# A change to a kernel

A Trainium2 kernel in raw Bass. Each change is traced through the code before it is run; then its result is given, and at the end why.

## The inputs

From the reference program:

~~~python
kernel_name = 'mk_recurrent_d1_jaxref_r8_216fce'
_drawn_inputs = setup_inputs
def setup_inputs(seed: int=0):
    np.random.seed(seed)
    _w = jnp.asarray
    def _L0_attn_setup():
        import jax, jax.numpy as jnp
        import numpy as np
        B, T, C, H = (2, 256, 256, 16)
        HD = C // H
        BASE = 10000.0
        def _rope_tables(seq_len, d):
            p = jnp.arange(d // 2, dtype=jnp.float32)
            theta = jnp.power(BASE, -2.0 ** p / d)
            pos = jnp.arange(1, seq_len + 1, dtype=jnp.float32)[:, None]
            c = pos * theta
            ang = jnp.concatenate([c, c], axis=-1)
            return (jnp.cos(ang), jnp.sin(ang))
        def _rope(x):
            d = x.shape[-1]
            cos, sin = _rope_tables(x.shape[-2], d)
            half = d // 2
            x_rot = jnp.concatenate([-x[..., half:], x[..., :half]], axis=-1)
            return x * cos + x_rot * sin
        key = jax.random.key(seed)
        k1, k2, k3 = jax.random.split(key, 3)
        x = jax.random.normal(k1, (B, T, C), dtype=jnp.float32)
        Wqkv = jax.random.normal(k2, (3 * C, C), dtype=jnp.float32) * 0.02
        bqkv = jnp.zeros((3 * C,), dtype=jnp.float32)
        Wo = jax.random.normal(k3, (C, C), dtype=jnp.float32) * 0.02
        bo = jnp.zeros((C,), dtype=jnp.float32)
        return {'x': x, 'Wqkv': Wqkv, 'bqkv': bqkv, 'Wo': Wo, 'bo': bo}
    _L0_attn_in = _L0_attn_setup()
    def _L0_ffn_setup():
        import math
        import jax, jax.numpy as jnp
        import numpy as np
        DIM = 256
        RANK = 8
        B, T = (4, 512)
        def _orthogonal(key, n):
            a = jax.random.normal(key, (n, n), dtype=jnp.float32)
            q, r = jnp.linalg.qr(a)
            q = q * jnp.sign(jnp.diagonal(r))[None, :]
            return q
        key = jax.random.key(seed)
        kx, kf = jax.random.split(key)
        x = jax.random.normal(kx, (B, T, DIM), dtype=jnp.float32)
        fkeys = jax.random.split(kf, RANK)
        factors = jnp.stack([_orthogonal(fkeys[r], DIM) * (r + 1) ** (-0.5) for r in range(RANK)])
        bias = jnp.zeros((DIM,), dtype=jnp.float32)
        return {'x': x, 'factors': factors, 'bias': bias}
    _L0_ffn_in = _L0_ffn_setup()
    _d = {'L0_attn_x': _L0_attn_in['x'], 'L0_attn_Wqkv': _L0_attn_in['Wqkv'], 'L0_attn_bqkv': _L0_attn_in['bqkv'], 'L0_attn_Wo': _L0_attn_in['Wo'], 'L0_attn_bo': _L0_attn_in['bo'], 'L0_ffn_factors': _L0_ffn_in['factors'], 'L0_ffn_bias': _L0_ffn_in['bias']}
    _x0 = _d['L0_attn_x']
    _d['L0_attn_x'] = jax.random.normal(jax.random.fold_in(jax.random.key(seed), 1), (4, 512, 256), dtype=_x0.dtype)
    del _x0
    return _d
def setup_inputs(seed=0):
    import zlib
    import numpy as np
    out = dict(_drawn_inputs(seed))
    spreads = {'L0_attn_bqkv': (0.0, 0.754), 'L0_attn_bo': (0.0, 0.397), 'L0_ffn_bias': (0.0, 0.8)}
    factors = {'L0_attn_Wqkv': 8.0, 'L0_attn_Wo': 4.974}
    for name, (base, spread) in spreads.items():
        noise = np.random.default_rng([zlib.crc32(name.encode()), seed]).standard_normal(out[name].shape)
        drawn = base * np.exp(spread * noise) if base else spread * noise
        out[name] = jnp.asarray(drawn.astype(out[name].dtype))
    for name, factor in factors.items():
        out[name] = (out[name] * factor).astype(out[name].dtype)
    return out
~~~

## The kernel

This version passes the check below.

~~~python
from contextlib import ExitStack
import numpy as np
import concourse.bass as bass
from concourse import mybir
ALU = mybir.AluOpType
ACT = mybir.ActivationFunctionType
AX_X = mybir.AxisListType.X
F32 = mybir.dt.float32
F32R = mybir.dt.float32r
BF16 = mybir.dt.bfloat16
P = 128
B, T, C = 4, 512, 256
H, HD = 16, 16
HALF = HD // 2
RANK = 8
QT = T // P
KC = C // P
Q_PARTS = (0, 0, 1, 1, 0, 2)
K_PARTS = (0, 1, 0, 1, 2, 0)
DOT_ROWS = len(Q_PARTS) * HD
SHIFT_ROWS = 2
ROWS = DOT_ROWS + SHIFT_ROWS
GROUPS = H // 4
PAIRS = H // 2
UNITS = 2
UH = H // UNITS
UR = P // UNITS
UP = PAIRS // UNITS
UG = GROUPS // UNITS
PARITIES = 2
STACKED_PARTS = (Q_PARTS, K_PARTS)
STACK_DMAS = 2 * 5
EPS = 1e-5
MASKED = -1e30
TWO_ONES = float(np.array([0x3F803F80], np.uint32).view(np.float32)[0])
SPLIT_PRODUCTS = ((0, 0), (0, 1), (1, 0))
SCORE_BANKS = 3
EXP_BANKS = 2
WORK_BANKS = 2
X_SLOTS = 3
PROB_SLOTS = 3
MAX_CHUNKS = 11
LEAD = 0.5
EXP_CHUNKS = 5
def max_chunk(group, c):
    h = 4 * group
    if c < 4:
        return 3, [h + c]
    if c < 8:
        return 2, [h + c - 4]
    if c < 10:
        return 1, [h + 2 * (c - 8), h + 2 * (c - 8) + 1]
    return 0, [h, h + 1, h + 2, h + 3]
def exp_chunk(pair, c):
    h = 2 * pair
    if c < 2:
        return [(h + c, 0, 0)]
    if c < 4:
        return [(h + c - 2, 1, 0), (h + c - 2, 3, 3 * P)]
    return [(h, 2, 0), (h + 1, 2, 2 * P)]
def prob_place(head, key_tile):
    for c in range(EXP_CHUNKS):
        for h, j, col in exp_chunk(head // 2, c):
            if (h, j) == (head, key_tile):
                return c, col
def timed(steps, start, end):
    return [(start + (end - start) * n / len(steps), step) for n, step in enumerate(steps)]
def attention_steps(b, u):
    s = []
    for pair in range(u * UP, (u + 1) * UP):
        before = (b * PAIRS + pair) // 2 - 1
        gb, g = before // GROUPS, before % GROUPS
        for c in range(EXP_CHUNKS):
            s.append(("scores", b, pair * EXP_CHUNKS + c))
            if pair % 2 == 0 and before >= 0:
                s += {1: [("values", gb, g)], 3: [("take_o", gb, g)]}.get(c, [])
            if pair % 2 == 1 and before >= 0 and c == 0:
                s.append(("turn_o", gb, g))
    return s
def plan():
    steps = []
    for b in range(B):
        at = float(UNITS * b)
        start, span = {0: (-3.2, 0.3), 1: (-1.3, 0.9), 3: (at - 2.8, 0.8)}.get(b, (at - 3.0, 0.8))
        for share, kind, i in (
                (-0.5, "stats", 0), (-0.4, "rstd", 0), (-0.1, "normalise", 0), (0.0, "turn_x", 0), (0.05, "turn_x", 1),
                (0.15, "project_qk", 0), (0.25, "project_qk", 1), (0.3, "rotate", 0), (0.45, "high", 0),
                (0.46, "project_qk", 2), (0.48, "project_qk", 3), (0.5, "rest", 0), (0.65, "middle", 0),
                (0.68, "rotate", 1), (0.7, "low", 0), (0.9, "high", 1), (0.95, "rest", 1),
                (1.1, "middle", 1), (1.15, "low", 1)):
            steps.append((start + span * share, (kind, b, i)))
        steps.append((start - 0.8 * span if b >= X_SLOTS else -9.0, ("load", b, 0)))
        steps += [(start + 1.2 * span, ("stack", b, u)) for u in range(UNITS)]
        start, span = (at - 1.35, 0.45) if b else (-2.0, 0.15)
        steps += timed([("project_vg", b, t) for t in range(QT)] + [("gate_tanh", b, 0), ("gate", b, 0)],
                       start, start + span)
        for u in range(UNITS):
            unit = at + u
            n = UG * MAX_CHUNKS
            steps += timed([("maxima", b, i) for i in range(u * n, (u + 1) * n)], unit - 1.0 - LEAD, unit - LEAD)
            steps.append((unit - LEAD + 0.02, ("shift", b, u)))
            steps += timed(attention_steps(b, u), unit, unit + 1)
        start = at + UNITS + 0.4
        steps += timed([("turn_y", b, 0), ("turn_y", b, 1), ("project_o", b, 0), ("project_o", b, 1)],
                       start, start + 0.2)
    end = UNITS * B
    g = GROUPS - 1
    steps += timed([("values", B - 1, g), ("take_o", B - 1, g), ("turn_o", B - 1, g)], end, end + 0.1)
    return [step for _, step in sorted(steps, key=lambda s: s[0])]
WORK_KINDS = ("turn_x", "project_qk", "project_vg", "shift", "turn_o", "turn_y", "project_o")
def block_kernel(nc, x, wqk, bqk, wv, wo, factors, bias_rows, cos, sin, out):
    steps = plan()
    seen, nth, work_order = {}, {}, []
    for step in steps:
        seen[step[0]] = seen.get(step[0], 0) + 1
        nth[step] = seen[step[0]]
        if step[0] in WORK_KINDS:
            work_order.append(step)
    work_use = {step: n for n, step in enumerate(work_order)}
    def count(kind, b, i=0):
        return nth[(kind, b, i)]
    with ExitStack() as ctx:
        def sb(name, shape, dt=F32):
            return ctx.enter_context(nc.sbuf_tensor(name, shape, dt))
        def bank(name):
            return ctx.enter_context(nc.psum_tensor(name, [P, 512], F32))
        def sem(name):
            return ctx.enter_context(nc.semaphore(name))
        ident = sb("ident", [P, P])
        ident_bf = sb("ident_bf", [P, P], BF16)
        later_k = sb("later_k", [P, P], BF16)
        later_q = sb("later_q", [P, P], BF16)
        cos_t = sb("cos_t", [P, T])
        sin_t = sb("sin_t", [P, T])
        wqk_sb = sb("wqk_sb", [P, 2, KC, 4 * P], F32R)
        bqk_sb = sb("bqk_sb", [P, 4])
        wvg_sb = sb("wvg_sb", [P, 2, KC, 2 * C], F32R)
        wo_sb = sb("wo_sb", [P, 2, KC, C], F32R)
        bias_sb = sb("bias_sb", [P, 3 * C])
        xbuf = sb("xbuf", [P, X_SLOTS, QT, C])
        stats = sb("stats", [P, QT, 6])
        moments = sb("moments", [P, QT, 2])
        rstd = sb("rstd", [P, QT])
        minus_half = sb("minus_half", [P, QT])
        xn = sb("xn", [P, QT, C])
        gate_t = xn
        xnT = sb("xnT", [P, 2, KC, T], F32R)
        rotated = [sb(f"rotated_{n}", [P, 2, T]) for n in "qk"]
        by_sin = sb("by_sin", [P, 2, T])
        parts = sb("parts", [P, 2, 3, 2, T], BF16)
        qk = [[sb(f"stack_{n}{i}", [P, H, T], BF16) for n in "qk"] for i in range(2)]
        vaug = sb("vaug", [P, 2, QT, H, HD + 1])
        gate = sb("gate", [P, 2, QT, C])
        rowmax = sb("rowmax", [P, QT, H])
        shift = sb("shift", [UH, SHIFT_ROWS, T], BF16)
        probs = sb("probs", [P, PROB_SLOTS, EXP_CHUNKS, T])
        oT = sb("oT", [P, T])
        rden = sb("rden", [P, QT, 4])
        y = sb("y", [P, QT, C])
        yT = sb("yT", [P, 2, KC, T], F32R)
        result = sb("result", [P, 2, 2, C])
        stage = probs[:, :, :, :].rearrange("p a c t -> p (a c t)")
        fac_end = KC * RANK * C
        fac = stage[:, 0:fac_end].rearrange("p (k r e) -> p k r e", k=KC, r=RANK)
        raw_qk = stage[:, fac_end:fac_end + KC * 4 * P].rearrange("p (k n) -> p k n", k=KC)
        raw_v, raw_o = (stage[:, a:a + KC * C].rearrange("p (k n) -> p k n", k=KC)
                        for a in (fac_end + KC * 4 * P, fac_end + KC * (4 * P + C)))
        score_ps = [bank(f"score_ps{i}") for i in range(SCORE_BANKS)]
        exp_ps = [bank(f"exp_ps{i}") for i in range(EXP_BANKS)]
        o_ps = bank("o_ps")
        work_ps = [bank(f"work_ps{i}") for i in range(WORK_BANKS)]
        s_weights = sem("weights_loaded")
        s_vweights = sem("vg_weights_loaded")
        s_x = [sem(f"x_loaded{i}") for i in range(X_SLOTS)]
        s_consts = sem("constants_built")
        s_pool_own = sem("pool_own")
        s_dve_own = sem("dve_own")
        s_ones = sem("value_ones_set")
        s_k_ones = sem("stack_ones_set")
        s_fac = sem("factors_loaded")
        s_bias = sem("bias_loaded")
        s_factors = sem("factors_summed")
        s_split_high = sem("weights_high")
        s_split = sem("weights_split")
        s_high_x = sem("xnT_high_ready")
        s_high_y = sem("yT_high_ready")
        done_pe = {k: sem(f"pe_{k}") for k in WORK_KINDS + ("maxima", "scores", "values")}
        taken = {k: sem(f"taken_{k}") for k in WORK_KINDS + ("maxima", "scores", "take_o")}
        s_moments = sem("moments_ready")
        s_rstd = sem("rstd_ready")
        s_xn = sem("xn_ready")
        s_rotated = sem("rotated_ready")
        s_high = sem("high_ready")
        s_rest = sem("rest_ready")
        s_middle = sem("middle_ready")
        s_low = sem("low_ready")
        s_placed = [sem("high_placed"), sem("middle_placed")]
        s_stack = [[sem(f"stacked{i}_{u}") for u in range(UNITS)] for i in range(PARITIES)]
        s_shift = [[sem(f"shift_stacked{i}_{u}") for u in range(UNITS)] for i in range(PARITIES)]
        s_gate_t = sem("gate_tanh_ready")
        s_gate = sem("gate_ready")
        s_gated = sem("output_gated")
        s_result = sem("result_ready")
        s_out = [sem(f"out_stored{i}") for i in range(2)]
        x_v = x.rearrange("b (t p) c -> b p t c", p=P)
        out_v = out.rearrange("b (t p) c -> b p t c", p=P)
        def work(step):
            return work_ps[work_use[step] % WORK_BANKS]
        def wait_work_bank(pe, step):
            n = work_use[step] - WORK_BANKS
            if n >= 0:
                before = work_order[n]
                pe.wait_ge(taken[before[0]], nth[before])
        block = ctx.enter_context(nc.Block())
        @block.sync
        def _(sp):
            sp.dma_start(xbuf[:, 0], x_v[0]).then_inc(s_x[0], 16)
            sp.dma_start(raw_qk, wqk.rearrange("(k p) n -> p k n", p=P)).then_inc(s_weights, 16)
            sp.dma_start(bqk_sb[:], bqk).then_inc(s_weights, 16)
            sp.dma_start(cos_t[:], cos).then_inc(s_weights, 16)
            sp.dma_start(sin_t[:], sin).then_inc(s_weights, 16)
            sp.dma_start(raw_v, wv.rearrange("(k p) n -> p k n", p=P)).then_inc(s_vweights, 16)
            sp.dma_start(raw_o, wo.rearrange("(k p) n -> p k n", p=P)).then_inc(s_vweights, 16)
            for k in range(KC):
                sp.dma_start(fac[:, k], factors[:, k * P:(k + 1) * P, :].rearrange("r p e -> p r e")
                             ).then_inc(s_fac, 16)
            sp.dma_start(bias_sb[:], bias_rows).then_inc(s_bias, 16)
            for kind, b, i in steps:
                if kind == "load" and b > 0:
                    if b >= X_SLOTS:
                        sp.wait_ge(s_result, count("project_o", b - X_SLOTS, 1))
                    sp.dma_start(xbuf[:, b % X_SLOTS], x_v[b]).then_inc(s_x[b % X_SLOTS], 16)
                elif kind == "stack":
                    if b >= PARITIES:
                        sp.wait_ge(done_pe["scores"], count("scores", b - PARITIES, (i + 1) * UP * EXP_CHUNKS - 1))
                    kept = (("high", s_high), ("middle", s_middle), ("low", s_low))
                    stacked = s_stack[b % PARITIES][i]
                    def place(n, part):
                        name, signal = kept[part]
                        sp.wait_ge(signal, count(name, b, n))
                        row = STACKED_PARTS[n].index(part) * HD
                        for half in range(2):
                            sp.dma_start(qk[b % PARITIES][n][row + half * HALF:row + (half + 1) * HALF,
                                                             i * UH:(i + 1) * UH, :],
                                         parts[i * UR:(i + 1) * UR, n, part, half, :]
                                         ).then_inc(stacked if part == 2 else s_placed[part], 16)
                    def repeat(n, part):
                        sp.wait_ge(s_placed[part], 2 * 16 * (2 * (UNITS * b + i) + n + 1))
                        stack = qk[b % PARITIES][n][:, i * UH:(i + 1) * UH, :]
                        first, *others = (g * HD for g, held in enumerate(STACKED_PARTS[n]) if held == part)
                        for row in others:
                            sp.dma_start(stack[row:row + HD], stack[first:first + HD]).then_inc(stacked, 16)
                    place(0, 0)
                    repeat(0, 0)
                    place(0, 1)
                    place(0, 2)
                    place(1, 0)
                    repeat(0, 1)
                    place(1, 1)
                    repeat(1, 0)
                    place(1, 2)
                    repeat(1, 1)
                elif kind == "project_o":
                    n = count(kind, b, i)
                    sp.wait_ge(s_result, n)
                    sp.dma_start(out_v[b, :, 2 * i:2 * i + 2, :], result[:, i]).then_inc(s_out[i], 16)
            for i in range(2):
                sp.wait_ge(s_out[i], 16 * B)
        products = [(k, parts_of) for k in range(KC) for parts_of in SPLIT_PRODUCTS]
        @block.tensor
        def _(pe):
            for step in steps:
                kind, b, i = step
                if kind in WORK_KINDS:
                    wait_work_bank(pe, step)
                    ps = work(step)
                if kind == "turn_x":
                    if b == 0 and i == 0:
                        pe.wait_ge(s_consts, 4)
                    pe.wait_ge(s_xn, count("normalise", b))
                    for t in range(QT):
                        mm = pe.transpose(ps[:, t * P:(t + 1) * P], xn[:, t, i * P:(i + 1) * P], ident[:])
                    mm.then_inc(done_pe[kind], 1)
                elif kind == "project_qk":
                    if b == 0 and i == 0:
                        pe.wait_ge(s_split, 1)
                    pe.wait_ge(taken["turn_x"], count("turn_x", b, KC - 1))
                    for n, (k, (a, m)) in enumerate(products):
                        mm = pe.matmul(ps[:, :], wqk_sb[:, a, k, i * P:(i + 1) * P], xnT[:, m, k, :],
                                       start=(n == 0), stop=(n == len(products) - 1))
                    mm.then_inc(done_pe[kind], 1)
                elif kind == "project_vg":
                    if b == 0 and i == 0:
                        pe.wait_ge(s_split, 4)
                    for n, (k, (a, m)) in enumerate(products):
                        mm = pe.matmul(ps[:, :], xnT[:, a, k, i * P:(i + 1) * P], wvg_sb[:, m, k, :],
                                       start=(n == 0), stop=(n == len(products) - 1))
                    mm.then_inc(done_pe[kind], 1)
                elif kind == "maxima":
                    n = count(kind, b, i)
                    if n > SCORE_BANKS:
                        pe.wait_ge(taken[kind], n - SCORE_BANKS)
                    if i % (UG * MAX_CHUNKS) == 0:
                        unit = i // (UG * MAX_CHUNKS)
                        pe.wait_ge(s_stack[b % PARITIES][unit], 16 * STACK_DMAS * (b // PARITIES + 1))
                    sps = score_ps[(n - 1) % SCORE_BANKS]
                    tile, heads = max_chunk(i // MAX_CHUNKS, i % MAX_CHUNKS)
                    width = (tile + 1) * P
                    for s, h in enumerate(heads):
                        pe.matmul(sps[:, s * width:(s + 1) * width],
                                  qk[b % 2][0][0:DOT_ROWS, h, tile * P:(tile + 1) * P],
                                  qk[b % 2][1][0:DOT_ROWS, h, 0:width], start=(s == 0), stop=False)
                    diagonal = sps[:, 0:len(heads) * width].rearrange("p (h k) -> p h k", k=width)[:, :, tile * P:]
                    mm = pe.matmul(diagonal, ident_bf[:], later_k[:].unsqueeze(1).broadcast_to([P, len(heads), P]), start=False, stop=True)
                    mm.then_inc(done_pe[kind], 1)
                elif kind == "shift":
                    pe.wait_ge(taken["maxima"], count("maxima", b, (i + 1) * UG * MAX_CHUNKS - 1))
                    for t in range(QT):
                        mm = pe.transpose(ps[0:UH, t * P:(t + 1) * P], rowmax[:, t, i * UH:(i + 1) * UH], ident[:])
                    mm.then_inc(done_pe[kind], 1)
                elif kind == "scores":
                    n = count(kind, b, i)
                    if n > EXP_BANKS:
                        pe.wait_ge(taken[kind], n - EXP_BANKS)
                    if i % (UP * EXP_CHUNKS) == 0:
                        unit = i // (UP * EXP_CHUNKS)
                        pe.wait_ge(s_shift[b % PARITIES][unit], 16 * SHIFT_ROWS * (b // PARITIES + 1))
                        if b == 0 and unit == 0:
                            pe.wait_ge(s_k_ones, PARITIES)
                    eps = exp_ps[(n - 1) % EXP_BANKS]
                    blocks = exp_chunk(i // EXP_CHUNKS, i % EXP_CHUNKS)
                    for n, (h, j, col) in enumerate(blocks):
                        pe.matmul(eps[:, col:col + T - j * P],
                                  qk[b % 2][1][0:ROWS, h, j * P:(j + 1) * P],
                                  qk[b % 2][0][0:ROWS, h, j * P:T], start=(n == 0), stop=False)
                    if len(blocks) == 1:
                        diagonal = eps[:, 0:P]
                    else:
                        step_c = blocks[1][2] // P
                        diagonal = eps[:, :].rearrange("p (n q) -> p n q", q=P)[:, 0:step_c + 1:step_c, :]
                    mm = pe.matmul(diagonal, ident_bf[:], later_q[:].unsqueeze(1).broadcast_to([P, len(blocks), P]), start=False, stop=True)
                    mm.then_inc(done_pe[kind], 1)
                elif kind == "values":
                    pe.wait_ge(taken["scores"], (b * PAIRS + 2 * i + 2) * EXP_CHUNKS)
                    n = count(kind, b, i)
                    if n > 1:
                        pe.wait_ge(taken["take_o"], n - 1)
                    if i == 0:
                        pe.wait_ge(taken["project_vg"], count("project_vg", b, QT - 1))
                        if b == 0:
                            pe.wait_ge(s_ones, 2)
                    for j in range(QT):
                        for s in range(4):
                            h = 4 * i + s
                            c, col = prob_place(h, j)
                            slot = (b * PAIRS + h // 2) % PROB_SLOTS
                            mm = pe.matmul(o_ps[32 * s:32 * s + HD + 1, j * P:T], vaug[:, b % 2, j, h, :],
                                           probs[:, slot, c, col:col + T - j * P],
                                           start=(j == 0), stop=(j == QT - 1))
                    mm.then_inc(done_pe[kind], 1)
                elif kind == "turn_o":
                    pe.wait_ge(taken["take_o"], count("take_o", b, i))
                    for t in range(QT):
                        mm = pe.transpose(ps[:, t * P:(t + 1) * P], oT[:, t * P:(t + 1) * P], ident[:])
                    mm.then_inc(done_pe[kind], 1)
                elif kind == "turn_y":
                    pe.wait_ge(taken["turn_o"], count("turn_o", b, GROUPS - 1))
                    for t in range(QT):
                        mm = pe.transpose(ps[:, t * P:(t + 1) * P], y[:, t, i * P:(i + 1) * P], ident[:])
                    mm.then_inc(done_pe[kind], 1)
                elif kind == "project_o":
                    pe.wait_ge(taken["turn_y"], count("turn_y", b, KC - 1))
                    for s in range(2):
                        t = 2 * i + s
                        for n, (k, (a, m)) in enumerate(products):
                            mm = pe.matmul(ps[:, s * C:(s + 1) * C], yT[:, a, k, t * P:(t + 1) * P],
                                           wo_sb[:, m, k, :], start=(n == 0), stop=(n == len(products) - 1))
                    mm.then_inc(done_pe[kind], 1)
        weight_splits = [(raw_qk, wqk_sb[:]), (raw_v, wvg_sb[:, :, :, 0:C]), (raw_o, wo_sb[:]),
                         (fac[:, :, 0, :], wvg_sb[:, :, :, C:])]
        def rotary_step(eng, kind, b, i):
            if kind == "rotate":
                eng.wait_ge(taken["project_qk"], count("project_qk", b, 2 * i + 1))
                eng.tensor_tensor(rotated[i][:, 0, :], rotated[i][:, 0, :], by_sin[:, 1, :], ALU.subtract)
                eng.tensor_tensor(rotated[i][:, 1, :], rotated[i][:, 1, :], by_sin[:, 0, :], ALU.add
                                  ).then_inc(s_rotated, 1)
            elif kind == "rest":
                eng.wait_ge(s_high, count("high", b, i))
                eng.tensor_tensor(rotated[i][:], rotated[i][:], parts[:, i, 0], ALU.subtract
                                  ).then_inc(s_rest, 1)
            else:
                eng.wait_ge(s_middle, count("middle", b, i))
                eng.tensor_tensor(parts[:, i, 2], rotated[i][:], parts[:, i, 1], ALU.subtract
                                  ).then_inc(s_low, 1)
        @block.vector
        def _(dve):
            own = [0]
            def after(instruction):
                own[0] += 1
                instruction.then_inc(s_dve_own, 1)
                dve.wait_ge(s_dve_own, own[0])
            def split_low(n):
                raw, split = weight_splits[n]
                dve.wait_ge(s_split_high, n + 1)
                dve.tensor_tensor(split[:, 1], raw, split[:, 0].bitcast(F32), ALU.subtract).then_inc(s_split, 1)
            for step in steps:
                kind, b, i = step
                if kind in WORK_KINDS:
                    ps = work(step)
                if kind == "turn_x":
                    dve.wait_ge(s_high_x, count(kind, b, i))
                    dve.tensor_tensor(xnT[:, 1, i, :], ps[:, :], xnT[:, 0, i, :].bitcast(F32), ALU.subtract
                                      ).then_inc(taken[kind], 1)
                    if b == 0 and i == KC - 1:
                        split_low(1)
                        split_low(2)
                        dve.memset(o_ps[:, :], 0.0).then_inc(s_ones, 1)
                elif kind == "turn_y":
                    dve.wait_ge(s_high_y, count(kind, b, i))
                    dve.tensor_tensor(yT[:, 1, i, :], ps[:, :], yT[:, 0, i, :].bitcast(F32), ALU.subtract
                                      ).then_inc(taken[kind], 1)
                if kind == "stats":
                    dve.wait_ge(s_x[b % X_SLOTS], 16 * (b // X_SLOTS + 1))
                    for t in range(QT):
                        last = dve.bn_stats(stats[:, t, :], xbuf[:, b % X_SLOTS, t, :])
                    after(last)
                    for t in range(QT):
                        last = dve.bn_aggr(moments[:, t, :], stats[:, t, :])
                    last.then_inc(s_moments, 1)
                elif kind == "normalise":
                    dve.wait_ge(s_rstd, count("rstd", b))
                    if b > 0:
                        dve.wait_ge(done_pe["turn_x"], count("turn_x", b - 1, KC - 1))
                        dve.wait_ge(s_gate, b)
                    for t in range(QT):
                        last = dve.tensor_scalar(xn[:, t, :], xbuf[:, b % X_SLOTS, t, :], moments[:, t, 0:1],
                                                 rstd[:, t:t + 1], ALU.subtract, ALU.mult)
                    last.then_inc(s_xn, 1)
                    if b == 0:
                        dve.memset(vaug[:, :, :, :, HD:HD + 1], 1.0).then_inc(s_ones, 1)
                        split_low(0)
                elif kind == "project_qk":
                    n = count(kind, b, i)
                    dve.wait_ge(done_pe[kind], n)
                    if n > 2 and i % 2 == 0:
                        dve.wait_ge(s_rotated, n // 2)
                    if b > 0 and i % 2 == 0:
                        dve.wait_ge(s_low, count("low", b - 1, i // 2))
                    dve.scalar_tensor_tensor(out=rotated[i // 2][:, i % 2, :], in0=ps[:, :], scalar=bqk_sb[:, i:i + 1],
                                             in1=cos_t[:], op0=ALU.add, op1=ALU.mult)
                    dve.scalar_tensor_tensor(out=by_sin[:, i % 2, :], in0=ps[:, :], scalar=bqk_sb[:, i:i + 1],
                                             in1=sin_t[:], op0=ALU.add, op1=ALU.mult
                                             ).then_inc(taken[kind], 1)
                elif kind == "project_vg":
                    dve.wait_ge(done_pe[kind], count(kind, b, i))
                    if b == 0 and i == 0:
                        dve.wait_ge(s_bias, 16)
                    if b >= 2 and i == 0:
                        dve.wait_ge(done_pe["values"], (b - 1) * GROUPS)
                        dve.wait_ge(s_result, count("project_o", b - 2, 1))
                    dve.tensor_tensor(vaug[:, b % 2, i, :, 0:HD],
                                      ps[:, 0:C].rearrange("p (h d) -> p h d", h=H),
                                      bias_sb[:, 0:C].rearrange("p (h d) -> p h d", h=H), ALU.add)
                    dve.scalar_tensor_tensor(out=gate[:, b % 2, i, :], in0=ps[:, C:2 * C],
                                             scalar=float(RANK) ** -0.5, in1=bias_sb[:, C:2 * C],
                                             op0=ALU.mult, op1=ALU.add).then_inc(taken[kind], 1)
                elif kind in ("rotate", "rest", "low") and b == 0:
                    if kind == "low" and i == 1:
                        split_low(3)
                    rotary_step(dve, kind, b, i)
                elif kind == "maxima":
                    dve.wait_ge(done_pe[kind], count(kind, b, i))
                    if b > 0 and i % (UG * MAX_CHUNKS) == 0:
                        unit = i // (UG * MAX_CHUNKS)
                        dve.wait_ge(done_pe["shift"], count("shift", b - 1, unit))
                    sps = score_ps[(count(kind, b, i) - 1) % SCORE_BANKS]
                    tile, heads = max_chunk(i // MAX_CHUNKS, i % MAX_CHUNKS)
                    width = (tile + 1) * P
                    dve.tensor_reduce(rowmax[:, tile, heads[0]:heads[0] + len(heads)],
                                      sps[:, 0:len(heads) * width].rearrange("p (h k) -> p h k", k=width),
                                      AX_X, ALU.max).then_inc(taken[kind], 1)
                elif kind == "shift":
                    n = count(kind, b, i)
                    dve.wait_ge(done_pe[kind], n)
                    if n > 1:
                        n -= 2
                        dve.wait_ge(s_shift[n // UNITS % PARITIES][n % UNITS],
                                    16 * SHIFT_ROWS * (n // UNITS // PARITIES + 1))
                    after(dve.tensor_scalar(shift[:, 0, :], ps[0:UH, :], -1.0, None, ALU.mult))
                    dve.scalar_tensor_tensor(out=shift[:, 1, :], in0=ps[0:UH, :], scalar=-1.0,
                                             in1=shift[:, 0, :], op0=ALU.mult, op1=ALU.subtract
                                             ).then_inc(taken[kind], 1)
                elif kind == "turn_o":
                    n = count(kind, b, i)
                    dve.wait_ge(done_pe[kind], n)
                    if i == 0 and b > 0:
                        dve.wait_ge(done_pe["turn_y"], count("turn_y", b - 1, KC - 1))
                    o = ps[:, :].rearrange("p (t h d) -> p t h d", t=QT, h=4)
                    after(dve.reciprocal(rden[:], o[:, :, :, HD]))
                    dve.tensor_tensor(y[:, :, 4 * HD * i:4 * HD * (i + 1)].rearrange("p t (h d) -> p t h d", h=4),
                                      o[:, :, :, 0:HD],
                                      rden[:].unsqueeze(3).broadcast_to([P, QT, 4, HD]), ALU.mult
                                      ).then_inc(taken[kind], 1)
                    if n < B * GROUPS:
                        dve.wait_ge(taken[kind], n)
                elif kind == "project_o":
                    dve.wait_ge(done_pe[kind], count(kind, b, i))
                    if b > 0:
                        dve.wait_ge(s_out[i], 16 * b)
                    for s in range(2):
                        r = dve.tensor_tensor(result[:, i, s, :], ps[:, s * C:(s + 1) * C], bias_sb[:, 2 * C:],
                                              ALU.add)
                    r.then_inc(taken[kind], 1)
        @block.scalar
        def _(act):
            def split_high(n):
                raw, split = weight_splits[n]
                act.activation(split[:, 0], raw, ACT.Copy).then_inc(s_split_high, 1)
            act.wait_ge(s_weights, 64)
            split_high(0)
            act.wait_ge(s_vweights, 32)
            split_high(1)
            split_high(2)
            for step in steps:
                kind, b, i = step
                if kind in WORK_KINDS:
                    ps = work(step)
                if kind == "turn_x":
                    act.wait_ge(done_pe[kind], count(kind, b, i))
                    if b > 0 and i == 0:
                        act.wait_ge(done_pe["project_qk"], count("project_qk", b - 1, 3))
                        act.wait_ge(done_pe["project_vg"], count("project_vg", b - 1, QT - 1))
                    act.activation(xnT[:, 0, i, :], ps[:, :], ACT.Copy).then_inc(s_high_x, 1)
                elif kind == "high":
                    n = count(kind, b, i)
                    act.wait_ge(s_rotated, n)
                    if b > 0:
                        for u in range(UNITS):
                            act.wait_ge(s_stack[(b - 1) % PARITIES][u],
                                        16 * STACK_DMAS * ((b - 1) // PARITIES + 1))
                    act.activation(parts[:, i, 0], rotated[i][:], ACT.Copy).then_inc(s_high, 1)
                elif kind == "middle":
                    if b == 0 and i == 0:
                        act.wait_ge(s_factors, 1)
                        split_high(3)
                    act.wait_ge(s_rest, count(kind, b, i))
                    act.activation(parts[:, i, 1], rotated[i][:], ACT.Copy).then_inc(s_middle, 1)
                elif kind == "gate_tanh":
                    act.wait_ge(taken["project_vg"], count("project_vg", b, QT - 1))
                    act.wait_ge(done_pe["turn_x"], count("turn_x", b, KC - 1))
                    act.activation(gate_t[:], gate[:, b % 2], ACT.Tanh, scale=0.5).then_inc(s_gate_t, 1)
                elif kind == "scores":
                    n = count(kind, b, i)
                    act.wait_ge(done_pe[kind], n)
                    pair = b * PAIRS + i // EXP_CHUNKS
                    if b == 0 and i == 0:
                        act.wait_ge(s_split, 4)
                    if pair >= PROB_SLOTS and i % EXP_CHUNKS == 0:
                        act.wait_ge(done_pe["values"], (pair - PROB_SLOTS) // 2 + 1)
                    act.activation(probs[:, pair % PROB_SLOTS, i % EXP_CHUNKS, :],
                                   exp_ps[(n - 1) % EXP_BANKS][:, :], ACT.Exp, scale=float(HD) ** -0.5
                                   ).then_inc(taken[kind], 1)
                elif kind == "shift":
                    act.wait_ge(taken["shift"], count("shift", b, i))
                    for r in range(SHIFT_ROWS):
                        act.dma_start(qk[b % PARITIES][0][DOT_ROWS + r:DOT_ROWS + r + 1, i * UH:(i + 1) * UH, :],
                                      shift[:, r, :]).then_inc(s_shift[b % PARITIES][i], 16)
                elif kind == "take_o":
                    n = count(kind, b, i)
                    act.wait_ge(done_pe["values"], n)
                    if n > 1:
                        act.wait_ge(done_pe["turn_o"], n - 1)
                    act.activation(oT[:], o_ps[:, :], ACT.Copy).then_inc(taken[kind], 1)
                elif kind == "turn_y":
                    act.wait_ge(done_pe[kind], count(kind, b, i))
                    if b > 0 and i == 0:
                        act.wait_ge(done_pe["project_o"], count("project_o", b - 1, 1))
                    act.activation(yT[:, 0, i, :], ps[:, :], ACT.Copy).then_inc(s_high_y, 1)
        @block.gpsimd
        def _(pool):
            own = [0]
            def after(instruction):
                own[0] += 1
                instruction.then_inc(s_pool_own, 1)
                pool.wait_ge(s_pool_own, own[0])
            after(pool.memset(ident[:], 0.0))
            pool.affine_select(out=ident[:], in_=ident[:], compare_op=ALU.not_equal, fill=1.0, base=0,
                               pattern=[[-1, P]], channel_multiplier=1).then_inc(s_consts, 1)
            pool.wait_ge(s_consts, 1)
            pool.tensor_copy(ident_bf[:], ident[:]).then_inc(s_consts, 1)
            pool.memset(later_k[:], 0.0)
            after(pool.memset(later_q[:], 0.0))
            pool.affine_select(out=later_k[:], in_=later_k[:], compare_op=ALU.is_ge, fill=MASKED, base=0,
                               pattern=[[-1, P]], channel_multiplier=1).then_inc(s_consts, 1)
            pool.affine_select(out=later_q[:], in_=later_q[:], compare_op=ALU.is_ge, fill=MASKED, base=0,
                               pattern=[[1, P]], channel_multiplier=-1).then_inc(s_consts, 1)
            after(pool.memset(minus_half[:], -0.5))
            def set_up():
                pool.wait_ge(s_fac, 16 * KC)
                half = RANK // 2
                while half > 1:
                    after(pool.tensor_tensor(fac[:, :, 0:half, :], fac[:, :, 0:half, :],
                                             fac[:, :, half:2 * half, :], ALU.add))
                    half //= 2
                pool.tensor_tensor(fac[:, :, 0, :], fac[:, :, 0, :], fac[:, :, 1, :],
                                   ALU.add).then_inc(s_factors, 1)
                pool.wait_ge(s_factors, 1)
                for n in range(PARITIES):
                    pool.memset(qk[n][1][DOT_ROWS:ROWS, :, :].bitcast(F32), TWO_ONES).then_inc(s_k_ones, 1)
                    pool.wait_ge(s_k_ones, n + 1)
            for kind, b, i in steps:
                if kind == "rstd":
                    pool.wait_ge(s_moments, b + 1)
                    if b > 0:
                        pool.wait_ge(s_xn, count("normalise", b - 1))
                    after(pool.tensor_scalar(rstd[:], moments[:, :, 1], EPS, None, ALU.add))
                    pool.tensor_tensor(rstd[:], rstd[:], minus_half[:], ALU.pow).then_inc(s_rstd, 1)
                    if b == 0:
                        set_up()
                elif kind in ("rotate", "rest", "low") and b > 0:
                    rotary_step(pool, kind, b, i)
                elif kind == "gate":
                    pool.wait_ge(s_gate_t, b + 1)
                    after(pool.tensor_scalar(gate_t[:], gate_t[:], 0.5, 0.5, ALU.mult, ALU.add))
                    pool.tensor_tensor(gate[:, b % 2], gate[:, b % 2], gate_t[:], ALU.mult
                                       ).then_inc(s_gate, 1)
                elif kind == "project_o":
                    n = count(kind, b, i)
                    pool.wait_ge(taken[kind], n)
                    pool.wait_ge(s_gate, b + 1)
                    pool.tensor_tensor(result[:, i], result[:, i], gate[:, b % 2, 2 * i:2 * i + 2, :],
                                       ALU.mult).then_inc(s_gated, 1)
                    pool.wait_ge(s_gated, n)
                    pool.tensor_tensor(result[:, i], result[:, i], xbuf[:, b % X_SLOTS, 2 * i:2 * i + 2, :],
                                       ALU.add).then_inc(s_result, 1)
def rope_tables():
    p = np.arange(HALF, dtype=np.float32)
    theta = np.power(np.float32(10000.0), -np.float32(2.0) ** p / np.float32(HD)).astype(np.float32)
    pos = np.arange(1, T + 1, dtype=np.float32)
    angle = (np.tile(np.repeat(theta, UH), UNITS)[:, None] * pos[None, :]).astype(np.float32)
    return np.cos(angle.astype(np.float64)).astype(np.float32), np.sin(angle.astype(np.float64)).astype(np.float32)
def kernel(L0_attn_x, L0_attn_Wqkv, L0_attn_bqkv, L0_attn_Wo, L0_attn_bo, L0_ffn_factors, L0_ffn_bias):
    import concourse.bacc as bacc
    from concourse.bass_utils import run_bass_kernel_spmd as run
    w = np.ascontiguousarray(L0_attn_Wqkv)
    bqkv = np.ascontiguousarray(L0_attn_bqkv)
    order = np.arange(2 * C).reshape(2, UNITS, UH, 2, HALF).transpose(0, 3, 1, 4, 2).reshape(-1)
    cos, sin = rope_tables()
    arrays = {
        "x": np.ascontiguousarray(L0_attn_x),
        "wqk": np.ascontiguousarray(w[order].T),
        "bqk": np.ascontiguousarray(bqkv[order].reshape(4, P).T),
        "wv": np.ascontiguousarray(w[2 * C:].T),
        "wo": np.ascontiguousarray(np.asarray(L0_attn_Wo).T),
        "factors": np.ascontiguousarray(L0_ffn_factors),
        "bias_rows": np.ascontiguousarray(np.broadcast_to(
            np.concatenate([bqkv[2 * C:], np.asarray(L0_ffn_bias), np.asarray(L0_attn_bo)]), (P, 3 * C))),
        "cos": cos,
        "sin": sin,
    }
    nc = bacc.Bacc("TRN2", target_bir_lowering=False, num_devices=1)
    args = [nc.dram_tensor(n, a.shape, mybir.dt.from_np(a.dtype), kind="ExternalInput").ap()
            for n, a in arrays.items()]
    out = nc.dram_tensor("out", (B, T, C), F32, kind="ExternalOutput").ap()
    block_kernel(nc, *args, out)
    return run(nc, [arrays], core_ids=[0]).results[0]["out"]
~~~

## The check

Each version is built for the chip and then run in the instruction-level simulator with its race detector on. The run must end, and the outputs must be finite and agree with the reference within bounds. A version can fail by a data race, a semaphore race, a deadlock, NaN or inf, wrong values, a read of memory that it has not written, or a refusal by the build. The simulator fills memory that was never written with NaN and refuses most reads of bytes that still belong to an earlier tile.

## Change 1, to the kernel above

~~~diff
--- before.py
+++ after.py
@@ -40,7 +40,6 @@
 X_SLOTS = 3
 PROB_SLOTS = 3
 MAX_CHUNKS = 11
-LEAD = 0.5
 EXP_CHUNKS = 5
 def max_chunk(group, c):
     h = 4 * group
@@ -72,37 +71,39 @@
         gb, g = before // GROUPS, before % GROUPS
         for c in range(EXP_CHUNKS):
             s.append(("scores", b, pair * EXP_CHUNKS + c))
-            if pair % 2 == 0 and before >= 0:
-                s += {1: [("values", gb, g)], 3: [("take_o", gb, g)]}.get(c, [])
-            if pair % 2 == 1 and before >= 0 and c == 0:
-                s.append(("turn_o", gb, g))
+            if before >= 0:
+                s += [(kind, gb, g) for kind, at in VALUES_AT if at == (pair % 2, c)]
     return s
+PROJECT = ((-3.2, 0.3), (-1.3, 0.9), (1.0, 0.8), (3.2, 0.8))
+PROJECT_VG = ((-2.0, 0.1), (0.65, 0.3), (2.65, 0.3), (4.65, 0.3))
+GATE = (-1.85, 0.95, 2.95, 4.95)
+OUTPUT = (2.4, 4.4, 6.4, 8.4)
+MAXIMA = ((-1.5, -0.5), (-0.5, 0.5), (0.5, 1.5), (1.5, 2.5), (2.5, 3.5), (3.5, 4.5), (4.5, 5.5), (5.5, 6.5))
+VALUES_AT = (("values", (0, 1)), ("take_o", (0, 3)), ("turn_o", (1, 0)))
+CHAIN_FIRST = (("stats", 0, -0.5), ("rstd", 0, -0.4), ("normalise", 0, -0.1), ("turn_x", 0, 0.0), ("turn_x", 1, 0.05),
+               ("project_qk", 0, 0.15), ("project_qk", 1, 0.25), ("rotate", 0, 0.3), ("high", 0, 0.45),
+               ("project_qk", 2, 0.46), ("project_qk", 3, 0.48), ("rest", 0, 0.5), ("middle", 0, 0.65),
+               ("rotate", 1, 0.68), ("low", 0, 0.7), ("high", 1, 0.9), ("rest", 1, 0.95),
+               ("middle", 1, 1.1), ("low", 1, 1.15), ("stack", 0, 1.2), ("stack", 1, 1.21))
+CHAIN = CHAIN_FIRST
 def plan():
     steps = []
     for b in range(B):
-        at = float(UNITS * b)
-        start, span = {0: (-3.2, 0.3), 1: (-1.3, 0.9), 3: (at - 2.8, 0.8)}.get(b, (at - 3.0, 0.8))
-        for share, kind, i in (
-                (-0.5, "stats", 0), (-0.4, "rstd", 0), (-0.1, "normalise", 0), (0.0, "turn_x", 0), (0.05, "turn_x", 1),
-                (0.15, "project_qk", 0), (0.25, "project_qk", 1), (0.3, "rotate", 0), (0.45, "high", 0),
-                (0.46, "project_qk", 2), (0.48, "project_qk", 3), (0.5, "rest", 0), (0.65, "middle", 0),
-                (0.68, "rotate", 1), (0.7, "low", 0), (0.9, "high", 1), (0.95, "rest", 1),
-                (1.1, "middle", 1), (1.15, "low", 1)):
-            steps.append((start + span * share, (kind, b, i)))
+        start, span = PROJECT[b]
+        steps += [(start + span * share, (kind, b, i)) for kind, i, share in (CHAIN if b else CHAIN_FIRST)]
         steps.append((start - 0.8 * span if b >= X_SLOTS else -9.0, ("load", b, 0)))
-        steps += [(start + 1.2 * span, ("stack", b, u)) for u in range(UNITS)]
-        start, span = (at - 1.35, 0.45) if b else (-2.0, 0.15)
-        steps += timed([("project_vg", b, t) for t in range(QT)] + [("gate_tanh", b, 0), ("gate", b, 0)],
-                       start, start + span)
+        start, span = PROJECT_VG[b]
+        steps += timed([("project_vg", b, t) for t in range(QT)], start, start + span)
+        steps += [(GATE[b], ("gate_tanh", b, 0)), (GATE[b], ("gate", b, 0))]
         for u in range(UNITS):
-            unit = at + u
+            unit = UNITS * b + u
             n = UG * MAX_CHUNKS
-            steps += timed([("maxima", b, i) for i in range(u * n, (u + 1) * n)], unit - 1.0 - LEAD, unit - LEAD)
-            steps.append((unit - LEAD + 0.02, ("shift", b, u)))
+            start, end = MAXIMA[unit]
+            steps += timed([("maxima", b, i) for i in range(u * n, (u + 1) * n)], start, end)
+            steps.append((end + 0.02, ("shift", b, u)))
             steps += timed(attention_steps(b, u), unit, unit + 1)
-        start = at + UNITS + 0.4
         steps += timed([("turn_y", b, 0), ("turn_y", b, 1), ("project_o", b, 0), ("project_o", b, 1)],
-                       start, start + 0.2)
+                       OUTPUT[b], OUTPUT[b] + 0.2)
     end = UNITS * B
     g = GROUPS - 1
     steps += timed([("values", B - 1, g), ("take_o", B - 1, g), ("turn_o", B - 1, g)], end, end + 0.1)
~~~

### Trace

1. The diff, hunk by hunk.
 - Hunk 1 deletes the constant `LEAD = 0.5`.
 - Hunk 2a, in `attention_steps`, replaces the two conditionals that insert `values`, `take_o` and `turn_o` with a comprehension over `VALUES_AT`.
 - Hunk 2b adds the tables `PROJECT`, `PROJECT_VG`, `GATE`, `OUTPUT`, `MAXIMA`, `VALUES_AT`, `CHAIN_FIRST` and `CHAIN`.
 - Hunk 2c, in `plan`, takes the times of the projection chain, stack, load, project_vg, gate, maxima, shift and output steps from those tables.
 - No tile, bank, semaphore, shape or engine instruction is edited. Only the order of `steps` can alter. That order sets each engine's stream, `nth`, `work_order` and `work_use`.

2. Names. Is `LEAD` still used? Its three uses were all in `plan`, and all three were replaced. `VALUES_AT` stands below `attention_steps` but is a module global looked up at call time, when `block_kernel` calls `plan`. Tuples in `CHAIN_FIRST` are `(kind, i, share)`, and the comprehension unpacks `for kind, i, share`, so the fields match. The local `at` in `attention_steps` belongs to its own comprehension.

3. Attention steps. Old: at even pairs c=1 gives `values` and c=3 gives `take_o`; at odd pairs c=0 gives `turn_o`, all only for `before >= 0`. New: the entries match `(pair % 2, c)` equal to (0,1), (0,3), (1,0) under the same guard.
 - b=0, u=0: pairs 0 and 1 have before=-1 and add nothing. Pair 2 has before=0 and adds values and take_o of group 0; pair 3 adds turn_o. That is 23 steps in both versions.
 - b=1, pair 0: before=8//2-1=3, so gb=0, g=3, as before.
 - Last pair, b=3, pair 7: before=31//2-1=14, group 2 of b=3. Group 3 is still appended at `end`.
 The list is identical, step for step.

4. Projection chain. Old starts: b=0 (-3.2, 0.3); b=1 (-1.3, 0.9); b=2 4-3.0=1.0, 0.8; b=3 6-2.8=3.2, 0.8. `PROJECT` holds these four. The nineteen shares agree one by one: stats -0.5, rstd -0.4, normalise -0.1, turn_x 0.0 and 0.05, project_qk 0.15, 0.25, 0.46, 0.48, rotate 0.3 and 0.68, high 0.45 and 0.9, rest 0.5 and 0.95, middle 0.65 and 1.1, low 0.7 and 1.15. `CHAIN = CHAIN_FIRST`, so b>0 uses the same list.

5. Stack. `("stack", 0)` keeps 1.2, while `("stack", 1)` moves to 1.21: -2.837, -0.211, 1.968 and 4.168. Could it cross another step that sync handles? Sync acts on load, stack and project_o only. Loads are at -9 and, for b=3, 3.2-0.64=2.56. Outputs are at 2.5 and 2.55, 4.5 and 4.55, and so on. None lies in [1.96, 1.968] or [4.16, 4.168]. The sync stream is unchanged. No other engine has a branch for `stack`.

6. Maxima, shift, output. Old maxima ran from unit-1.5 to unit-0.5 for units 0 to 7: (-1.5,-0.5) up to (5.5,6.5), which is `MAXIMA`. All halves are exact, and `end + 0.02` equals `unit - LEAD + 0.02`. Output was 2b+2.4, namely 2.4, 4.4, 6.4, 8.4, the same. The waits on `s_stack`, `taken["maxima"]` and `done_pe["shift"]` keep their counts. At 2.5 the first project_o step of b=0 ties with the first maxima of unit 4; b=0 is still inserted first.

7. project_vg. Old: six steps over 0.15 (b=0) or 0.45, spacing 0.025 or 0.075. New: four steps over 0.1 or 0.3, the same spacing. b=0: -2.0, -1.975, -1.95, -1.925. b=1: 0.65, 0.725, 0.8, 0.875. b=2 starts at 2.65, b=3 at 4.65. Values are equal up to rounding, so ties need a look. Scores fall at n/23 or n/26 and maxima at 0.5+n/22: 0.15·26=3.9, 0.65·26=16.9, 0.3·22=6.6 and the rest are not whole numbers, so none ties. One tie exists: `project_vg(2,2)` at 2.65+0.15=2.8 and `stats(3)` at 3.2-0.4=2.8.

8. Could rounding swap that pair, and would it matter? Only Vector handles both. Work-bank order holds only work kinds, and `stats` is not one. If stats(3) goes first, Vector waits for `s_x[0]` at 32. Load 3 at 2.56 waits for `s_result` at 2, which follows project_o(0,1) at 2.55, earlier on PE, Vector and Pool alike. None of these needs project_vg(2,2), so no cycle forms. stats writes `stats` and `moments`; project_vg writes `vaug` and `gate`. Old `moments` readers are closed too: normalise(2) precedes both and had waited for `s_rstd`. Inside `stats`, `after(last)` still stands before bn_aggr. Either order is sound.

9. Gate. b=0: tanh moves from -1.9 and gate from -1.875 to -1.85; the next step is stats(1) at -1.75. b=1: tanh stays near 0.95, gate moves from 1.025 to 0.95. Equal times rely on insertion order, with gate_tanh added before gate; they sit on different engines with `s_gate_t` between them anyway. Pool's neighbours for b=1 are rstd(2) at 0.68 and rotate(2,0) at 1.24. For b=2 they are rstd(3) at 2.88 and rotate(3,0) at 3.44. For b=3 they are project_o(1,1) at 4.55 and project_o(2,0) at 6.5. The gate step stays between the same neighbours each time. On Scalar, 0.95 is 21.85/23 and 24.7/26, clear of any scores step.

10. Vector's normalise(2) at 0.92 waits for `s_gate` 2, which gate(1) posts. Does the new time build a cycle? gate_tanh(1) needs taken project_vg(1,3), issued at 0.875 before that normalise. The scores ahead of it on Scalar, up to 21/23=0.913, need PE work placed before 0.92, and its maxima are already taken by Vector. The chain moves forward.

11. Weighing. Per-engine streams come out the same, except perhaps one harmless tie at 2.8. The work-bank rotation and every `nth` used in a wait stay consistent, since both are derived from `steps`. The riskiest place is normalise(2) overwriting `xn`/`gate_t` while gate(1) uses it; `dve.wait_ge(s_gate, b)` closes it. No fault was found, so the forecast is that the version passes.

Verdict before the run: it passes the check (chance of passing: 97 in 100).

### Result

The version passed the check.

## Why change 1 passed

A near version deadlocked:

~~~text
DeadlockException: Deadlock detected!
simulate(): machine quiescent with 39 timeline(s) still parked — deadlock:
  core 0 I-178: parked on SemWait { wait: SyncWait { sync_type: semaphore, id: 141, ant_name: Some("high_ready"), wait_mode: sem_ge_imm, wait_value: Some(5), wait_reg: None }, receive_overhead_ns: 0 }
  core 0 I-2648: parked on SemWait { wait: SyncWait { sync_type: semaphore, id: 156, ant_name: Some("gate_ready"), wait_mode: sem_ge_imm, wait_value: Some(2), wait_reg: None }, receive_overhead_ns: 7 }
[cut]
~~~

From that version to this one:

~~~diff
--- before.py
+++ after.py
@@ -76,5 +76,5 @@
     return s
 PROJECT = ((-3.2, 0.3), (-1.3, 0.9), (1.0, 0.8), (3.2, 0.8))
-PROJECT_VG = ((-2.0, 0.15), (0.65, 0.45), (2.65, 0.45), (4.65, 0.45))
+PROJECT_VG = ((-2.0, 0.1), (0.65, 0.3), (2.65, 0.3), (4.65, 0.3))
 GATE = (-1.85, 0.95, 2.95, 4.95)
 OUTPUT = (2.4, 4.4, 6.4, 8.4)
~~~

Only schedule times change. The tightest place is batch 1's gate. Vector's `normalise` for batch 2 stands at 0.92 and runs `dve.wait_ge(s_gate, b)` with b=2. The second gate post needs Scalar's `gate_tanh`, which waits for `taken["project_vg"]` of tile 3, an increment that Vector itself makes. That tile must therefore precede 0.92 in Vector's stream.

`PROJECT_VG` with span 0.3 over four steps puts it at 0.65+0.225=0.875, where the old six-step span of 0.45 had put it.

The near version kept 0.45 over four steps: spacing 0.1125, tile 3 at 0.9875. Vector reaches normalise(2) first and waits for `s_gate` at 2. Scalar's tanh waits for tile 3, and Pool's gate waits for the tanh. The message's `gate_ready` wait at 2 is likely Vector's. The `high_ready` wait at 5 is likely sync's `place(0, 0)` for batch 2, stuck downstream because high(2,0) needs the projection that follows normalise(2).

The rule comes from the code: each engine issues its steps in `steps` order, so a wait cannot precede the same engine's own contribution to it.

On a chip. No chip run of this version is shown, and a pass in the simulator leaves that open.

The trace in hindsight. The forecast was right. Step 10 decided it: it follows normalise(2) at 0.92 through gate(1) and tanh(1) to Vector's project_vg(1,3) at 0.875, the ring that closed in the near version. Step 7 supplied the spacing, 0.3/4 = 0.45/6 = 0.075. Step 11 names the same `s_gate` wait but stresses the overwrite of `xn`; the near run shows its deadlock side. The pass settles step 8's doubt about the rounding tie at 2.8, for the order the sort produced; the other order was not run.

To carry over. When a schedule table replaces computed times, recompute the spacing for the new step count, and check that each engine's own contribution to a ring of waits still precedes its wait in the sorted list.
